# A change to a kernel

A Trainium2 kernel in raw Bass. Each change is traced through the code before it is run; then its result is given, and at the end why.

## The inputs

The reference program's inputs, by name, type and shape:

~~~text
x: float32 [32, 64, 256]
ctx_1024: float32 [32, 1601, 256]
mask_BxSxS2_bk0: bool [32, 64, 1601]
L0_xattn_Wq: float32 [256, 256]
L0_xattn_Wk: float32 [256, 256]
L0_xattn_Wv: float32 [256, 256]
L0_attn_in_proj_w: float32 [1024, 256]
L0_attn_conv_w: float32 [512, 4]
L0_attn_conv_b: float32 [512]
L0_attn_x_proj_w: float32 [33, 512]
L0_attn_A_log: float32 [512, 16]
L0_attn_D_param: float32 [512]
L0_attn_dt_w: float32 [512, 1]
L0_attn_dt_b: float32 [512]
L0_attn_out_w: float32 [256, 512]
L0_attn_ln_g: float32 [512]
L0_attn_ln_b: float32 [512]
L0_ffn_gate_weight: float32 [8, 256]
L0_ffn_shared_gate_up: float32 [1876, 256]
L0_ffn_shared_down: float32 [256, 938]
L0_ffn_experts_gate_up: float32 [8, 1876, 256]
L0_ffn_experts_down: float32 [8, 256, 938]
~~~

## The kernel

This version passes the check below. Parts that the changes do not touch are left out, as marked.

~~~python
from contextlib import ExitStack
import numpy as np
import concourse.bass as bass
from concourse import mybir
F32 = mybir.dt.float32
BF16 = mybir.dt.bfloat16
F16 = mybir.dt.float16
U8 = mybir.dt.uint8
U32 = mybir.dt.uint32
ALU = mybir.AluOpType
ACT = mybir.ActivationFunctionType
AX = mybir.AxisListType
P = 128
BATCH, SEQ, DIM = 32, 64, 256
TOKENS = BATCH * SEQ
TILES = TOKENS // P
HALVES = DIM // P
CTX = 1601
KROWS = CTX // P
KREST = CTX - KROWS * P
KT = KROWS + 1
INNER, STATE, TAPS = 512, 16, 4
Q = INNER // P
CHUNK = 512
CHUNKS = TOKENS // CHUNK
CB = CHUNK // SEQ
PADDED = SEQ + TAPS - 1
EXPERTS, TOPK, FF = 8, 2, 938
FP = 118
FG = 8
SLOTS = 256
SLOT_TILES = TOKENS * TOPK // SLOTS + EXPERTS - 1
# ... lines 33 to 36 left out
        self.sem, self.n = sem, 0
# ... lines 38 to 41 left out
def build(nc, x, ctx_rows, mask_t, wq, wk, wv_t, in_w_t, conv_w, conv_b, bc_w_t, dt_row_t, a_log,
# ... lines 43 to 46 left out
    def sem(name):
        stage_sems.append(nc.alloc_semaphore(name=name))
        return stage_sems[-1]
# ... lines 50 to 53 left out
    def sb(stack, name, shape, dt=F32):
        return stack.enter_context(nc.sbuf_tensor(name, shape, dt))
    with keep:
        xres = sb(keep, "xres", [P, TILES, DIM])
        xnT = sb(keep, "xnT", [P, HALVES, TOKENS])
        ident = sb(keep, "ident", [P, P])
# ... lines 60 to 63 left out
        banks = [keep.enter_context(nc.psum_tensor(f"bank{i}", [P, 512], F32)) for i in range(8)]
        ten_rows = [None]
        xs_rows = nc.dram_tensor("xs_rows", (SLOT_TILES * SLOTS, DIM), F32, kind="Internal").ap()
        ys_rows = nc.dram_tensor("ys_rows", (SLOT_TILES * SLOTS, DIM), F32, kind="Internal").ap()
        def layernorm(tag, stack, before=None):
            xn = sb(stack, f"xn_{tag}", [P, TILES, DIM])
# ... lines 70 to 72 left out
            xn_ready, turned, bank_free = sem(f"xn_ready_{tag}"), sem(f"turned_{tag}"), sem(f"turn_free_{tag}")
            def vector(dve):
                for i in range(TILES):
                    if before:
                        before(dve, i)
                    dve.bn_stats(stats[:, i, :], xres[:, i, :]).then_inc(stats_done, 1)
# ... lines 79 to 82 left out
                dve.reciprocal(rstd[:, :], rstd[:, :]).then_inc(rstd_done, 1)
                dve.wait_ge(rstd_done, 1)
                for i in range(TILES):
                    dve.tensor_scalar(xn[:, i, :], xres[:, i, :], meanvar[:, i, 0:1], rstd[:, i:i + 1],
                                      ALU.subtract, ALU.mult).then_inc(xn_ready, 1)
            def scalar(act):
                act.wait_ge(aggr_done, TILES)
                act.activation(rstd[:, :], meanvar[:, :, 1], ACT.Sqrt, bias=epsc[:, 0:1]).then_inc(std_done, 1)
                for g in range(TILES // 2):
                    act.wait_ge(turned, g + 1)
                    act.copy(xnT[:, :, g * 2 * P:(g + 1) * 2 * P],
                             banks[g % 2][:, :].rearrange("p (h t) -> p h t", h=HALVES)).then_inc(bank_free, 1)
            def tensor(pe):
                for g in range(TILES // 2):
                    pe.wait_ge(xn_ready, 2 * g + 2)
                    if g >= 2:
                        pe.wait_ge(bank_free, g - 1)
                    for h in range(HALVES):
                        for t in range(2):
                            at = (h * 2 + t) * P
                            last = pe.transpose(banks[g % 2][:, at:at + P],
                                                xn[:, 2 * g + t, h * P:(h + 1) * P], ident[:, :])
                    last.then_inc(turned, 1)
# ... lines 106 to 112 stand in the diff
                wk_sb = sb(first, "wk_sb", [P, HALVES, DIM])
                wqk = sb(first, "wqk", [P, HALVES, DIM])
                x_in = [sem(f"x_in{i}") for i in range(4)]
                zero = sb(first, "zero", [P, DIM])
# ... lines 117 to 123 stand in the diff
                with nc.Block() as block:
                    @block.sync
                    def _(sp):
                        for c in range(4):
                            sp.dma_start(xres[:, c * nx:(c + 1) * nx, :],
                                         x[c * nx * P:(c + 1) * nx * P, :].rearrange("(i p) d -> p i d", p=P)
                                         ).then_inc(x_in[c], 16)
                        sp.dma_start(ident[:, :], ident_in).then_inc(ident_in_s, 16)
                        for dst, src in ((wq_sb, wq), (wk_sb, wk), (wv_sb, wv_t)):
                            sp.dma_start(dst[:, :, :], src.rearrange("(h p) d -> p h d", p=P)).then_inc(w_in, 16)
                        sp.wait_ge(zero_set, 1)
                        sp.dma_start(xs_rows.rearrange("(p r) d -> p r d", p=P),
                                     zero[:, :].unsqueeze(1).broadcast_to([P, SLOT_TILES * SLOTS // P, DIM])).then_inc(xs_zeroed, 16)
                        sp.wait_ge(w_in, 48)
                        sp.wait_ge(xs_zeroed, 16)
                    @block.vector
                    def _(dve):
# ... lines 141 to 146 stand in the diff
                        sca(act)
                        for k in range(HALVES):
                            act.wait_ge(wqk_done, k + 1)
                            act.copy(wqk[:, k, :], banks[2 + k][:, 0:DIM]).then_inc(wqk_copied, 1)
# ... lines 151 to 157 stand in the diff
                        pe.wait_ge(w_in, 48)
                        ten(pe)
                        for k in range(HALVES):
                            for h in range(HALVES):
                                mm = pe.matmul(banks[2 + k][:, 0:DIM], wq_sb[:, h, k * P:(k + 1) * P], wk_sb[:, h, :],
                                               start=(h == 0), stop=(h == HALVES - 1))
                            mm.then_inc(wqk_done, 1)
                        pe.wait_ge(wqk_copied, HALVES)
                        pe.wait_ge(ln_copied, TILES // 2)
# ... lines 167 to 386 stand in the diff
            cw = sb(st, "cw", [P, Q, TAPS])
            cb = sb(st, "cb", [P, Q])
            bc_w = sb(st, "bc_w", [P, Q, 2 * STATE])
            dt_row = sb(st, "dt_row", [P, Q, P])
            a_neg = sb(st, "a_neg", [P, Q, STATE])
            dpar = sb(st, "dpar", [P, Q])
            dtw = sb(st, "dtw", [P, Q])
            dtb = sb(st, "dtb", [P, Q])
            out_w = sb(st, "out_w", [P, Q, DIM])
# ... lines 396 to 399 left out
            sel = sb(st, "sel", [6 * STATE, 2 * STATE, P // 2], U32)
# ... lines 401 to 412 left out
            with nc.Block() as block:
                @block.sync
                def _(sp):
                    for dst, src in loads:
                        with nc.allow_non_contiguous_dma("a few small vectors"):
                            sp.dma_start(dst[tuple([slice(None)] * len(dst.shape))], src).then_inc(weights_in, 16)
                    sp.wait_ge(weights_in, 16 * len(loads))
                @block.vector
                def _(dve):
# ... lines 422 to 424 left out
                    for q in range(Q):
                        dve.tensor_scalar(d_diag[:, q, :], ident[:, :], dpar[:, q:q + 1], None, ALU.mult).then_inc(small_set, 1)
                @block.scalar
                def _(act):
                    sca(act)
                    act.wait_ge(weights_in, 16 * len(loads))
                    act.activation(a_neg[:, :, :], a_neg[:, :, :], ACT.Exp).then_inc(a_exp, 1)
                    act.wait_ge(a_exp, 1)
                    act.mul(a_neg[:, :, :], a_neg[:, :, :], -1.0).then_inc(a_done, 1)
# ... lines 434 to 438 left out
            xb = sb(st, "xb", [P, Q, CHUNK])
            sz = sb(st, "sz", [P, Q, CHUNK])
            dt = sb(st, "dt", [P, Q, CHUNK])
            xdt = sb(st, "xdt", [P, Q, CHUNK])
            tmp = sb(st, "tmp", [P, Q, CHUNK])
            tmp2 = sb(st, "tmp2", [P, Q, CHUNK])
            tmp3 = sb(st, "tmp3", [P, Q, CHUNK])
            small = sb(st, "small", [P, Q, CHUNK], U8)
            bc_parts = sb(st, "bc_parts", [6 * STATE, CHUNK], BF16)
            bc_mid = sb(st, "bc_mid", [2 * STATE, CHUNK], BF16)
            bc_rest = sb(st, "bc_rest", [2 * STATE, CHUNK])
# ... lines 450 to 478 left out
            with nc.Block() as block:
                @block.tensor
                def _(pe):
# ... lines 482 to 498 left out
                    def chunk(c, first=False):
                        for k in range(2 * Q):
# ... lines 501 to 507 left out
                            for h in range(HALVES):
                                mm = pe.matmul(banks[b][:, :], in_w[:, h, k * P:(k + 1) * P],
                                               xnT[:, h, bass.ds(c * CHUNK, CHUNK)], start=(h == 0), stop=(h == HALVES - 1))
                            mm.then_inc(in_done[b], 1)
                        pe.wait_ge(in_copied[0], 2 * c + 2)
                        pe.wait_ge(in_copied[1], 2 * c + 2)
                        for q in range(Q):
                            pe.wait_ge(xb_ready, Q * c + q + 1)
                            mm = pe.matmul(banks[0][:, :], dt_row[:, q, :], xb[:, q, :], start=(q == 0), stop=(q == Q - 1))
                        mm.then_inc(dt_done, 1)
                        for q in range(Q):
                            mm = pe.matmul(banks[1][0:2 * STATE, :], bc_w[:, q, :], xb[:, q, :], start=(q == 0), stop=(q == Q - 1))
                        mm.then_inc(bc_done, 1)
# ... lines 521 to 538 left out
                        for q in range(Q):
                            pe.wait_ge(y_copied, Q * c + q + 1)
                            mm = pe.matmul(banks[0][:, :], mean_w[:, :], yc[:, q, :], start=(q == 0), stop=(q == Q - 1))
                        mm.then_inc(mean_done, 1)
                        for q in range(Q):
                            pe.wait_ge(sq_ready, Q * c + q + 1)
                            mm = pe.matmul(banks[1][:, :], mean_w[:, :], sq[:, q, :], start=(q == 0), stop=(q == Q - 1))
                        mm.then_inc(var_done, 1)
                        pe.wait_ge(yfin, Q * c + Q)
                        for t in range(CHUNK // P):
                            if t >= 2:
                                pe.wait_ge(op_added, 4 * c + t - 1)
                            for q in range(Q):
                                mm = pe.matmul(banks[2 + t % 2][:, 0:DIM], yc[:, q, t * P:(t + 1) * P], out_w[:, q, :],
                                               start=(q == 0), stop=(q == Q - 1))
                            mm.then_inc(op_done, 1)
# ... lines 555 to 559 left out
                def _(act):
                    def states(c, j, s, first=False):
# ... lines 562 to 566 left out
                        act.copy(b_sb[s][:, :], BB[s][:, :]).then_inc(b_copied[s], 1)
                        for q in range(Q):
                            if q == 0 and not first:
                                act.wait_ge(h_ready[s], Q * k)
                            act.activation(dA[s][:, q, :, 1:SEQ], dt[:, q, :].rearrange("p (b l) -> p b l", l=SEQ)[:, :, 1:SEQ],
                                           ACT.Exp, scale=a_neg[:, q, bass.ds(n, 1)]).then_inc(dA_ready[s], 1)
                    def chunk(c, first=False):
                        for k in range(2 * Q):
                            b, q = k % 4, k % Q
                            act.wait_ge(in_done[b], 2 * c + k // 4 + 1)
                            if k < Q:
                                if k == 0 and not first:
                                    act.wait_ge(conv_done, Q * c)
                                act.copy(xpad[:, q, :, TAPS - 1:PADDED],
                                         banks[b][:, :].rearrange("p (b l) -> p b l", l=SEQ)).then_inc(in_copied[b], 1)
# ... lines 582 to 624 left out
                def _(dve):
# ... lines 626 to 639 left out
                    def chunk(c, first=False):
# ... lines 641 to 653 left out
                        hi, mid, lo = (bc_parts[2 * STATE * k:2 * STATE * (k + 1), :] for k in range(3))
                        base = 5 * c
# ... lines 656 to 667 left out
                        steps = 7 * c
# ... lines 669 to 698 left out
                        for t in range(CHUNK // P):
                            dve.wait_ge(op_done, 4 * c + t + 1)
                            rows = xres[:, bass.ds(4 * c + t, 1), :].rearrange("p o d -> p (o d)")
# ... lines 702 to 725 left out
        with ExitStack() as st:
            X = EXPERTS
# ... lines 728 to 734 left out
            xh = [sb(st, f"xn_{n}", [P, HALVES, TOKENS], F16) for n in ("hi", "lo")]
            raw = [sb(st, f"raw_gu{h}", [P, 2 * FG * FP]) for h in range(HALVES)] + [sb(st, "raw_down", [FP, FG, DIM])]
            gu = [[sb(st, f"gu_{n}{w}", [P, HALVES, 2 * FG * FP], F16) for n in ("hi", "lo")] for w in range(2)]
            down = [[sb(st, f"down_{n}{w}", [FP, FG, DIM], F16) for n in ("hi", "lo")] for w in range(2)]
# ... lines 739 to 759 left out
            before = sb(small_st, "before", [P, X, TILES])
# ... lines 761 to 777 left out
            with nc.Block() as block:
# ... lines 779 to 797 left out
                def _(pe):
# ... lines 799 to 801 left out
                    for t in range(TILES):
                        for h in range(HALVES):
                            mm = pe.matmul(banks[2][:, t * X:(t + 1) * X], xnT[:, h, t * P:(t + 1) * P],
# ... lines 805 to 895 left out
            xsT = [[sb(st, f"xsT_{n}{p}", [P, HALVES, SLOTS], F16) for n in ("hi", "lo")] for p in range(2)]
            sg = [sb(st, f"sg{b}", [FP, 2, SLOTS]) for b in range(2)]
            h32 = [sb(st, f"h32_{b}", [FP, 2, SLOTS]) for b in range(2)]
            hh = [[sb(st, f"h_{n}{p}", [FP, FG, SLOTS], F16) for n in ("hi", "lo")] for p in range(2)]
# ... lines 900 to 915 left out
            GB, UB, DB, TB = banks[0:2], banks[2:4], banks[4:6], banks[6:8]
# ... lines 917 to 982 left out
                    def wait(semaphore, n):
                        if not (isinstance(n, int) and n <= 0):
                            pe.wait_ge(semaphore, n)
                    def turn(c, p):
                        pe.wait_ge(xs_in[p], 16 * c + 16)
                        wait(xs_lo[p], c)
                        for h in range(HALVES):
                            for t in range(2):
                                at = (h * 2 + t) * P
                                mm = pe.transpose(TB[p][:, at:at + P], xs_in_sb[p][:, t, h * P:(h + 1) * P], ident[:, :])
                        mm.then_inc(xs_turned[p], 1)
# ... lines 994 to 1016 left out
                    def project(m, p, u, w):
                        pe.wait_ge(w_lo[2], u + 1)
                        for b in range(2):
                            pe.wait_ge(h_lo[b], 2 * m + 2)
                        for t in range(2):
                            wait(d_taken[t], m)
                            n = 0
                            for g in range(FG):
                                for wp, hp in PASSES:
                                    mm = pe.matmul(DB[t][:, 0:DIM], hh[p][hp][:, g, t * P:(t + 1) * P], down[w][wp][:, g, :],
                                                   start=(n == 0), stop=(n == 3 * FG - 1))
                                    n += 1
                            mm.then_inc(d_done[t], 1)
# ... lines 1030 to 1040 left out
                    def wait(semaphore, n):
                        if not (isinstance(n, int) and n <= 0):
                            act.wait_ge(semaphore, n)
# ... lines 1044 to 1083 left out
                    def wait(semaphore, n):
                        if not (isinstance(n, int) and n <= 0):
                            dve.wait_ge(semaphore, n)
# ... lines 1087 to 1191 left out
~~~

## The check

Each version is built for the chip and then run in the instruction-level simulator with its race detector on. The run must end, and the outputs must be finite and agree with the reference within bounds. A version can fail by a data race, a semaphore race, a deadlock, NaN or inf, wrong values, a read of memory that it has not written, or a refusal by the build. The simulator fills memory that was never written with NaN and refuses most reads of bytes that still belong to an earlier tile.

## Change 1, to the kernel above

~~~diff
--- before.py
+++ after.py
@@ -106,7 +106,7 @@
             return vector, scalar, tensor, bank_free
         att = ExitStack()
         with att:
-            qkT = sb(att, "qkT", [P, HALVES, TOKENS])
+            qk = [sb(att, f"qk_{n}", [P, HALVES, TOKENS], F16) for n in ("hi", "lo")]
             wv_sb = sb(att, "wv_sb", [P, HALVES, DIM])
             with ExitStack() as first:
                 wq_sb = sb(first, "wq_sb", [P, HALVES, DIM])
@@ -117,7 +117,7 @@
                 zero_set, xs_zeroed = sem("zero_set"), sem("xs_zeroed")
                 ident_in_s, w_in, eps_set = sem("ident_loaded"), sem("attention_weights_loaded"), sem("eps_set")
                 wqk_done, wqk_copied = sem("wqk_done"), sem("wqk_copied")
-                qk_done, qk_copied = sem("qk_done"), sem("qk_copied")
+                qk_done, qk_hi, qk_lo = sem("qk_done"), sem("qk_hi"), sem("qk_lo")
                 nx = TILES // 4
                 vec, sca, ten, ln_copied = layernorm(
                     "a", first, lambda dve, i: dve.wait_ge(x_in[i // nx], 16) if i % nx == 0 else None)
@@ -141,6 +141,11 @@
                         dve.memset(epsc[:, :], EPS).then_inc(eps_set, 1)
                         dve.memset(zero[:, :], 0.0).then_inc(zero_set, 1)
                         vec(dve)
+                        for n in range(HALVES * CHUNKS):
+                            h, c = n % HALVES, n // HALVES
+                            dve.wait_ge(qk_hi, n + 1)
+                            dve.tensor_tensor(qk[1][:, h, c * CHUNK:(c + 1) * CHUNK], banks[4 + n % 4][:, :],
+                                              qk[0][:, h, c * CHUNK:(c + 1) * CHUNK], ALU.subtract).then_inc(qk_lo, 1)
                     @block.scalar
                     def _(act):
                         act.wait_ge(eps_set, 1)
@@ -151,7 +156,7 @@
                         for n in range(HALVES * CHUNKS):
                             h, c = n % HALVES, n // HALVES
                             act.wait_ge(qk_done, n + 1)
-                            act.copy(qkT[:, h, c * CHUNK:(c + 1) * CHUNK], banks[4 + n % 4][:, :]).then_inc(qk_copied, 1)
+                            act.copy(qk[0][:, h, c * CHUNK:(c + 1) * CHUNK], banks[4 + n % 4][:, :]).then_inc(qk_hi, 1)
                     @block.tensor
                     def _(pe):
                         pe.wait_ge(ident_in_s, 16)
@@ -167,220 +172,309 @@
                         for n in range(HALVES * CHUNKS):
                             h, c = n % HALVES, n // HALVES
                             if n >= 4:
-                                pe.wait_ge(qk_copied, n - 3)
+                                pe.wait_ge(qk_lo, n - 3)
                             for k in range(HALVES):
                                 mm = pe.matmul(banks[4 + n % 4][:, :], wqk[:, k, h * P:(h + 1) * P],
                                                xnT[:, k, c * CHUNK:(c + 1) * CHUNK],
                                                start=(k == 0), stop=(k == HALVES - 1))
                             mm.then_inc(qk_done, 1)
             with ExitStack() as st:
-                ctx_sb = [sb(st, f"ctx{s}", [P, KT, DIM]) for s in range(2)]
-                ctxT = [sb(st, f"ctxT{s}", [P, KT * HALVES, P]) for s in range(2)]
-                mask_words = [sb(st, f"mask{s}", [P, KT, SEQ // 4], U32) for s in range(2)]
+                RAW, NAT, TWO = 2, 4, 2
+                raw = [sb(st, f"ctx_raw{n}", [P, KT, DIM]) for n in range(RAW)]
+                nat = [[sb(st, f"ctx_{x}{n}", [P, KT, DIM], F16) for x in ("hi", "lo")] for n in range(NAT)]
+                ctxT = [sb(st, f"ctxT{n}", [P, KT * HALVES, 2, P], F16) for n in range(TWO)]
+                mask_words = [sb(st, f"mask{n}", [P, KT, SEQ // 4], U32) for n in range(NAT)]
                 mask_sb = [m[:, :, :].bitcast(U8) for m in mask_words]
-                sc = [sb(st, f"scores{s}", [P, KT, SEQ]) for s in range(2)]
-                rowmax = [sb(st, f"rowmax{s}", [P, KT]) for s in range(2)]
-                rowsum = [sb(st, f"rowsum{s}", [P, KT]) for s in range(2)]
-                rowinv = [sb(st, f"rowinv{s}", [P, KT]) for s in range(2)]
+                sc = [sb(st, f"scores{n}", [P, KT, SEQ]) for n in range(TWO)]
+                pr = [[sb(st, f"probs_{x}{n}", [P, KT, SEQ], F16) for x in ("hi", "lo")] for n in range(TWO)]
+                rowmax = [sb(st, f"rowmax{n}", [P, KT]) for n in range(TWO)]
+                rowsum = [sb(st, f"rowsum{n}", [P, KT]) for n in range(TWO)]
+                rowinv = [sb(st, f"rowinv{n}", [P, KT]) for n in range(TWO)]
                 fill = sb(st, "fill", [P, KT, SEQ])
-                pcT = sb(st, "pcT", [P, HALVES, P])
+                ident16 = sb(st, "ident16", [P, P], F16)
+                pcT = [sb(st, f"pcT{n}", [P, HALVES, P]) for n in range(TWO)]
+                SB, TB, PB, OB = banks[0:2], banks[2:6], banks[6], banks[7]
+                TB16 = [t[:, :].bitcast(F16) for t in TB]
+                ident16_set = sem("ident16_set")
                 own_turn = sem("own_turn")
                 cleared, fill_set = sem("padding_cleared"), sem("fill_set")
-                ctx_in = [sem(f"ctx_in{s}") for s in range(2)]
-                turned = [sem(f"ctx_turned{b}") for b in range(2)]
-                turn_free = [sem(f"turn_bank_free{b}") for b in range(2)]
-                s_done = [sem(f"scores_done{s}") for s in range(2)]
-                s_copied = [sem(f"scores_copied{s}") for s in range(2)]
-                s_masked = [sem(f"scores_masked{s}") for s in range(2)]
-                s_max = [sem(f"scores_max{s}") for s in range(2)]
-                s_shift = [sem(f"scores_shifted{s}") for s in range(2)]
-                s_exp = [sem(f"scores_exp{s}") for s in range(2)]
-                s_sum = [sem(f"scores_sum{s}") for s in range(2)]
-                s_inv = [sem(f"scores_inverse{s}") for s in range(2)]
-                p_ready = [sem(f"probs_ready{s}") for s in range(2)]
+                ctx_in = [sem(f"ctx_in{n}") for n in range(RAW)]
+                nat_hi_b, nat_hi_a = sem("ctx_hi_b"), sem("ctx_hi_a")
+                nat_lo_b, nat_lo_a = sem("ctx_lo_b"), sem("ctx_lo_a")
+                turned = sem("ctx_turned")
+                ev_act, ev_dve = sem("turned_copied_act"), sem("turned_copied_dve")
+                s_done, s_copied, s_masked = sem("scores_done"), sem("scores_copied"), sem("scores_masked")
+                s_max, s_shift, s_exp = sem("scores_max"), sem("scores_shifted"), sem("scores_exp")
+                s_sum, s_inv, p_full = sem("scores_sum"), sem("scores_inverse"), sem("probs_full")
+                p_hi, p_lo = sem("probs_hi"), sem("probs_lo")
                 pv_done, pv_copied = sem("pv_done"), sem("pv_copied")
                 o_done, o_added = sem("attention_out_done"), sem("attention_out_added")
-                GROUPS = [list(range(g, min(g + 4, KT * HALVES))) for g in range(0, KT * HALVES, 4)]
+                BLOCKS = KT * HALVES * 2
+                PER = 8
+                GROUPS = [(g, min(g + PER, BLOCKS)) for g in range(0, BLOCKS, PER)]
                 NG = len(GROUPS)
+                BY_ACT = (2, 5)
+                BY_DVE = tuple(g for g in range(NG) if g not in BY_ACT)
                 PARTS = [(0, 7), (7, KT)]
-                PAIRS = BATCH // 2
+                A, B = (0, 6), (6, KT)
+                P_SCALE = 4096.0
+                def wait(engine, semaphore, n):
+                    if not (isinstance(n, int) and n <= 0):
+                        engine.wait_ge(semaphore, n)
+                def steps(engine, step):
+                    head, tail = 2, BATCH - 2
+                    for k in range(-2, head):
+                        step(0, 0, k)
+                    with engine.Fori(0, (tail - head) // NAT) as j:
+                        for c in range(NAT):
+                            step(NAT * j, NAT // 2 * j, head + c)
+                    for k in range(tail, BATCH + 1):
+                        step(0, 0, k)
+                def exists(base, c):
+                    return not isinstance(base, int) or 0 <= c < BATCH
+                def copied(engine, base, c, g):
+                    while g < 0:
+                        g, c = g + NG, c - 1
+                    by, s_ = (BY_ACT, ev_act) if g in BY_ACT else (BY_DVE, ev_dve)
+                    wait(engine, s_, base * len(by) + c * len(by) + by.index(g) + 1 if exists(base, c) else 0)
                 with nc.Block() as block:
                     @block.sync
                     def _(sp):
-                        sp.wait_ge(cleared, 4)
-                        def load(i, s):
-                            base = (2 * i + s) * CTX
-                            rows, rest = bass.ds(base, KROWS * P), bass.ds(base + KROWS * P, KREST)
-                            sp.dma_start(ctx_sb[s][:, 0:KROWS, :],
-                                         ctx_rows[rows, :].rearrange("(p t) d -> p t d", t=KROWS)).then_inc(ctx_in[s], 16)
-                            sp.dma_start(mask_words[s][:, 0:KROWS, :],
-                                         mask_t[rows, :].rearrange("(p t) q -> p t q", t=KROWS)).then_inc(ctx_in[s], 16)
-                            sp.dma_start(ctx_sb[s][0:KREST, KROWS, :], ctx_rows[rest, :]).then_inc(ctx_in[s], 16)
-                            sp.dma_start(mask_words[s][0:KREST, KROWS, :], mask_t[rest, :]).then_inc(ctx_in[s], 16)
-                        load(0, 0)
-                        load(0, 1)
-                        with sp.Fori(1, PAIRS) as i:
-                            for s in range(2):
-                                sp.wait_ge(pv_done, 2 * i + s - 1)
-                                sp.wait_ge(s_masked[s], 2 * i)
-                                load(i, s)
+                        def load(base, c):
+                            n, m = c % RAW, c % NAT
+                            first = (base + c) * CTX
+                            rows, rest = bass.ds(first, KROWS * P), bass.ds(first + KROWS * P, KREST)
+                            wait(sp, nat_lo_a, base + c - 1)
+                            wait(sp, nat_lo_b, base + c - 1)
+                            sp.dma_start(raw[n][:, 0:KROWS, :],
+                                         ctx_rows[rows, :].rearrange("(p t) d -> p t d", t=KROWS)).then_inc(ctx_in[n], 16)
+                            sp.dma_start(mask_words[m][:, 0:KROWS, :],
+                                         mask_t[rows, :].rearrange("(p t) q -> p t q", t=KROWS)).then_inc(ctx_in[n], 16)
+                            sp.dma_start(raw[n][0:KREST, KROWS, :], ctx_rows[rest, :]).then_inc(ctx_in[n], 16)
+                            sp.dma_start(mask_words[m][0:KREST, KROWS, :], mask_t[rest, :]).then_inc(ctx_in[n], 16)
+                        sp.wait_ge(cleared, RAW + NAT)
+                        for b in range(NAT):
+                            load(0, b)
+                        with sp.Fori(0, BATCH // NAT - 1) as j:
+                            for c in range(NAT):
+                                load(NAT * j, NAT + c)
                     @block.vector
                     def _(dve):
-                        for s in range(2):
-                            dve.memset(ctx_sb[s][:, KROWS, :], 0.0).then_inc(cleared, 1)
-                            dve.memset(mask_words[s][:, KROWS, :], 0).then_inc(cleared, 1)
+                        for n in range(RAW):
+                            dve.memset(raw[n][:, KROWS, :], 0.0).then_inc(cleared, 1)
+                        for n in range(NAT):
+                            dve.memset(mask_words[n][:, KROWS, :], 0).then_inc(cleared, 1)
                         dve.memset(fill[:, :, :], 1e-9).then_inc(fill_set, 1)
+                        dve.tensor_copy(ident16[:, :], ident[:, :]).then_inc(ident16_set, 1)
                         dve.wait_ge(fill_set, 1)
-                        def softmax(i, s):
-                            for n, (a, b) in enumerate(PARTS):
-                                k = 2 * i + n + 1
-                                view = sc[s][:, a:b, :]
-                                if n == 0:
-                                    dve.wait_ge(ctx_in[s], 64 * i + 64)
-                                dve.wait_ge(s_copied[s], k)
-                                dve.sem_inc(own_turn, 1)
-                                dve.copy_predicated(view, mask_sb[s][:, a:b, :], fill[:, a:b, :]).then_inc(s_masked[s], 1)
-                                dve.wait_ge(s_masked[s], k)
-                                dve.tensor_reduce(rowmax[s][:, a:b], view, AX.X, ALU.max).then_inc(s_max[s], 1)
-                            for n, (a, b) in enumerate(PARTS):
-                                k = 2 * i + n + 1
-                                view = sc[s][:, a:b, :]
-                                dve.wait_ge(s_exp[s], k)
-                                dve.tensor_reduce(rowsum[s][:, a:b], view, AX.X, ALU.add).then_inc(s_sum[s], 1)
-                                dve.wait_ge(s_sum[s], k)
-                                dve.reciprocal(rowinv[s][:, a:b], rowsum[s][:, a:b]).then_inc(s_inv[s], 1)
-                                dve.wait_ge(s_inv[s], k)
-                                dve.tensor_tensor(view, view, rowinv[s][:, a:b].unsqueeze(2).broadcast_to([P, b - a, SEQ]),
-                                                  ALU.mult).then_inc(p_ready[s], 1)
-                        def add_out(i):
-                            dve.wait_ge(o_done, i + 1)
-                            dve.tensor_tensor(xres[:, bass.ds(i, 1), :].rearrange("p o d -> p (o d)"),
-                                              xres[:, bass.ds(i, 1), :].rearrange("p o d -> p (o d)"),
-                                              banks[7][:, 0:DIM], ALU.add).then_inc(o_added, 1)
-                        softmax(0, 0)
-                        with dve.Fori(0, PAIRS - 1) as i:
-                            softmax(i, 1)
-                            softmax(i + 1, 0)
-                            add_out(i)
-                        softmax(PAIRS - 1, 1)
-                        add_out(PAIRS - 1)
+                        def mask_max(base, c, n):
+                            a, b = PARTS[n]
+                            k = 2 * base + 2 * c + n + 1
+                            view = sc[c % TWO][:, a:b, :]
+                            dve.wait_ge(s_copied, k)
+                            dve.sem_inc(own_turn, 1)
+                            dve.copy_predicated(view, mask_sb[c % NAT][:, a:b, :], fill[:, a:b, :]).then_inc(s_masked, 1)
+                            dve.wait_ge(s_masked, k)
+                            dve.tensor_reduce(rowmax[c % TWO][:, a:b], view, AX.X, ALU.max).then_inc(s_max, 1)
+                        def sums(base, c, n):
+                            a, b = PARTS[n]
+                            k = 2 * base + 2 * c + n + 1
+                            dve.wait_ge(s_exp, k)
+                            dve.tensor_reduce(rowsum[c % TWO][:, a:b], sc[c % TWO][:, a:b, :], AX.X, ALU.add).then_inc(s_sum, 1)
+                            dve.wait_ge(s_sum, k)
+                            dve.reciprocal(rowinv[c % TWO][:, a:b], rowsum[c % TWO][:, a:b]).then_inc(s_inv, 1)
+                        def low(base, c, n):
+                            a, b = PARTS[n]
+                            dve.wait_ge(p_hi, 2 * base + 2 * c + n + 1)
+                            dve.scalar_tensor_tensor(pr[c % TWO][1][:, a:b, :], sc[c % TWO][:, a:b, :], P_SCALE,
+                                                     pr[c % TWO][0][:, a:b, :], ALU.mult, ALU.subtract).then_inc(p_lo, 1)
+                        def turned_out(base, c, groups):
+                            for g in groups:
+                                a, b = GROUPS[g]
+                                if g == 0:
+                                    wait(dve, s_done, 2 * base + 2 * c - 2)
+                                dve.wait_ge(turned, NG * base + NG * c + g + 1)
+                                dve.tensor_copy(ctxT[c % TWO][:, a // 2:b // 2, :, :],
+                                                TB16[(NG * c + g) % 4][:, 0:(b - a) * P]
+                                                .rearrange("p (b x k) -> p b x k", x=2, k=P)).then_inc(ev_dve, 1)
+                        def step(base, half, c):
+                            if exists(base, c):
+                                dve.wait_ge(ctx_in[c % RAW], 64 * half + 64 * (c // 2) + 64)
+                                mask_max(base, c, 0)
+                                mask_max(base, c, 1)
+                            if exists(base, c + 1):
+                                turned_out(base, c + 1, (0, 1))
+                            if exists(base, c):
+                                sums(base, c, 0)
+                            if exists(base, c + 1):
+                                turned_out(base, c + 1, (3,))
+                            if exists(base, c):
+                                sums(base, c, 1)
+                            if exists(base, c + 1):
+                                turned_out(base, c + 1, (4,))
+                            if exists(base, c + 2):
+                                d = c + 2
+                                a, b = B
+                                dve.wait_ge(nat_hi_b, base + d + 1)
+                                dve.tensor_tensor(nat[d % NAT][1][:, a:b, :], raw[d % RAW][:, a:b, :], nat[d % NAT][0][:, a:b, :],
+                                                  ALU.subtract).then_inc(nat_lo_b, 1)
+                            if exists(base, c + 1):
+                                turned_out(base, c + 1, (6,))
+                            if exists(base, c):
+                                low(base, c, 0)
+                                low(base, c, 1)
+                            if c % 2 == 0 and exists(base, c - 2):
+                                i = half + c // 2 - 1
+                                dve.wait_ge(o_done, i + 1)
+                                rows = xres[:, bass.ds(i, 1), :].rearrange("p o d -> p (o d)")
+                                dve.tensor_tensor(rows, rows, OB[:, 0:DIM], ALU.add).then_inc(o_added, 1)
+                        steps(dve, step)
+                        i = BATCH // 2 - 1
+                        dve.wait_ge(o_done, i + 1)
+                        dve.tensor_tensor(xres[:, i, :], xres[:, i, :], OB[:, 0:DIM], ALU.add).then_inc(o_added, 1)
                     @block.gpsimd
                     def _(pool):
-                        def shift(i, s):
-                            for n, (a, b) in enumerate(PARTS):
-                                k = 2 * i + n + 1
-                                view = sc[s][:, a:b, :]
-                                pool.wait_ge(s_max[s], k)
-                                pool.tensor_tensor(view, view, rowmax[s][:, a:b].unsqueeze(2).broadcast_to([P, b - a, SEQ]),
-                                                   ALU.subtract).then_inc(s_shift[s], 1)
-                        with pool.Fori(0, PAIRS) as i:
-                            shift(i, 0)
-                            shift(i, 1)
+                        def shift(base, c, n):
+                            a, b = PARTS[n]
+                            view = sc[c % TWO][:, a:b, :]
+                            pool.wait_ge(s_max, 2 * base + 2 * c + n + 1)
+                            pool.tensor_tensor(view, view, rowmax[c % TWO][:, a:b].unsqueeze(2).broadcast_to([P, b - a, SEQ]),
+                                               ALU.subtract).then_inc(s_shift, 1)
+                        def normalize(base, c, n):
+                            a, b = PARTS[n]
+                            view = sc[c % TWO][:, a:b, :]
+                            pool.wait_ge(s_inv, 2 * base + 2 * c + n + 1)
+                            pool.tensor_tensor(view, view, rowinv[c % TWO][:, a:b].unsqueeze(2).broadcast_to([P, b - a, SEQ]),
+                                               ALU.mult).then_inc(p_full, 1)
+                        def step(base, half, c):
+                            if exists(base, c):
+                                shift(base, c, 0)
+                                shift(base, c, 1)
+                                normalize(base, c, 0)
+                                normalize(base, c, 1)
+                            if exists(base, c + 2):
+                                d = c + 2
+                                a, b = A
+                                pool.wait_ge(nat_hi_a, base + d + 1)
+                                pool.tensor_tensor(nat[d % NAT][1][:, a:b, :], raw[d % RAW][:, a:b, :], nat[d % NAT][0][:, a:b, :],
+                                                   ALU.subtract).then_inc(nat_lo_a, 1)
+                        steps(pool, step)
                     @block.scalar
                     def _(act):
-                        def turn_out(i, s):
-                            for g, blocks in enumerate(GROUPS):
-                                n = s * NG + g
-                                act.wait_ge(turned[n % 2], NG * i + n // 2 + 1)
-                                act.copy(ctxT[s][:, blocks[0]:blocks[-1] + 1, :],
-                                         banks[n % 2][:, 0:len(blocks) * P].rearrange("p (b k) -> p b k", k=P)
-                                         ).then_inc(turn_free[n % 2], 1)
-                        def copy_scores(i, s, first=False):
-                            for n, (a, b) in enumerate(PARTS):
-                                k = 2 * i + n + 1
-                                act.wait_ge(s_done[s], k)
-                                if n == 0 and not first:
-                                    act.wait_ge(pv_done, 2 * i + s - 1)
-                                act.mul(sc[s][:, a:b, :], banks[2 + 2 * s + n][:, 0:(b - a) * SEQ]
-                                        .rearrange("p (t q) -> p t q", q=SEQ), DIM ** -0.5).then_inc(s_copied[s], 1)
-                        def exps(i, s):
-                            for n, (a, b) in enumerate(PARTS):
-                                k = 2 * i + n + 1
-                                view = sc[s][:, a:b, :]
-                                act.wait_ge(s_shift[s], k)
-                                act.activation(view, view, ACT.Exp).then_inc(s_exp[s], 1)
-                        def pv_out(i, s, first=False):
-                            act.wait_ge(pv_done, 2 * i + s + 1)
-                            if s == 0 and not first:
-                                act.wait_ge(o_done, i)
-                            act.copy(pcT[:, :, s * SEQ:(s + 1) * SEQ],
-                                     banks[6][:, 0:HALVES * SEQ].rearrange("p (h q) -> p h q", q=SEQ)
-                                     ).then_inc(pv_copied, 1)
-                        def pair(i, first=False, last=False):
-                            exps(i, 0)
-                            turn_out(i, 1)
-                            copy_scores(i, 1, first)
-                            pv_out(i, 0, first)
-                            exps(i, 1)
-                            if not last:
-                                turn_out(i + 1, 0)
-                                copy_scores(i + 1, 0)
-                            pv_out(i, 1)
-                        turn_out(0, 0)
-                        copy_scores(0, 0, first=True)
-                        pair(0, first=True)
-                        with act.Fori(1, PAIRS - 1) as i:
-                            pair(i)
-                        pair(PAIRS - 1, last=True)
+                        def copy_scores(base, c, n):
+                            a, b = PARTS[n]
+                            act.wait_ge(s_done, 2 * base + 2 * c + n + 1)
+                            wait(act, p_lo, 2 * base + 2 * c - 2)
+                            act.mul(sc[c % TWO][:, a:b, :], SB[n][:, 0:(b - a) * SEQ]
+                                    .rearrange("p (t q) -> p t q", q=SEQ), DIM ** -0.5).then_inc(s_copied, 1)
+                        def exps(base, c, n):
+                            a, b = PARTS[n]
+                            view = sc[c % TWO][:, a:b, :]
+                            act.wait_ge(s_shift, 2 * base + 2 * c + n + 1)
+                            act.activation(view, view, ACT.Exp).then_inc(s_exp, 1)
+                        def high(base, c, n):
+                            a, b = PARTS[n]
+                            act.wait_ge(p_full, 2 * base + 2 * c + n + 1)
+                            wait(act, pv_done, base + c - 1)
+                            act.mul(pr[c % TWO][0][:, a:b, :], sc[c % TWO][:, a:b, :], P_SCALE).then_inc(p_hi, 1)
+                        def rows_hi(base, half, c, tiles, done):
+                            a, b = tiles
+                            act.wait_ge(ctx_in[c % RAW], 64 * half + 64 * (c // 2) + 64)
+                            wait(act, pv_done, base + c - 3)
+                            act.copy(nat[c % NAT][0][:, a:b, :], raw[c % RAW][:, a:b, :]).then_inc(done, 1)
+                        def turned_out(base, c, g):
+                            a, b = GROUPS[g]
+                            act.wait_ge(turned, NG * base + NG * c + g + 1)
+                            act.copy(ctxT[c % TWO][:, a // 2:b // 2, :, :], TB16[(NG * c + g) % 4][:, 0:(b - a) * P]
+                                     .rearrange("p (b x k) -> p b x k", x=2, k=P)).then_inc(ev_act, 1)
+                        def step(base, half, c):
+                            if exists(base, c):
+                                copy_scores(base, c, 0)
+                                copy_scores(base, c, 1)
+                            if exists(base, c + 2):
+                                rows_hi(base, half, c + 2, B, nat_hi_b)
+                            if exists(base, c):
+                                exps(base, c, 0)
+                            if exists(base, c + 1):
+                                turned_out(base, c + 1, 2)
+                            if exists(base, c):
+                                exps(base, c, 1)
+                            if exists(base, c + 1):
+                                turned_out(base, c + 1, 5)
+                            if exists(base, c + 2):
+                                rows_hi(base, half, c + 2, A, nat_hi_a)
+                            if exists(base, c):
+                                high(base, c, 0)
+                                high(base, c, 1)
+                            if exists(base, c - 1):
+                                d = c - 1
+                                pair = half + d // 2
+                                act.wait_ge(pv_done, base + d + 1)
+                                if d % 2 == 0:
+                                    wait(act, o_done, pair - 1)
+                                act.mul(pcT[d // 2 % TWO][:, :, d % 2 * SEQ:(d % 2 + 1) * SEQ],
+                                        PB[:, 0:HALVES * SEQ].rearrange("p (h q) -> p h q", q=SEQ),
+                                        1.0 / P_SCALE).then_inc(pv_copied, 1)
+                        steps(act, step)
                     @block.tensor
                     def _(pe):
-                        def turn(i, s, first=False):
-                            pe.wait_ge(ctx_in[s], 64 * i + 64)
-                            for g, blocks in enumerate(GROUPS):
-                                n = s * NG + g
-                                if not (first and n < 2):
-                                    pe.wait_ge(turn_free[n % 2], NG * i + n // 2)
-                                for at, blk in enumerate(blocks):
-                                    t, h = blk // HALVES, blk % HALVES
-                                    mm = pe.transpose(banks[n % 2][:, at * P:(at + 1) * P],
-                                                      ctx_sb[s][:, t, h * P:(h + 1) * P], ident[:, :])
-                                mm.then_inc(turned[n % 2], 1)
-                        def scores(i, s, first=False):
-                            for n in (s * NG + NG - 1, s * NG + NG - 2):
-                                pe.wait_ge(turn_free[n % 2], NG * i + n // 2 + 1)
-                            if not first:
-                                pe.wait_ge(s_copied[s], 2 * i)
+                        PASSES = ((0, 0), (0, 1), (1, 0))
+                        def scores(base, c):
+                            copied(pe, base, c, NG - 1)
+                            copied(pe, base, c, BY_ACT[-1])
+                            wait(pe, s_copied, 2 * base + 2 * c)
                             for n, (a, b) in enumerate(PARTS):
                                 for t in range(a, b):
+                                    i = 0
                                     for h in range(HALVES):
-                                        mm = pe.matmul(banks[2 + 2 * s + n][:, (t - a) * SEQ:(t - a + 1) * SEQ],
-                                                       ctxT[s][:, t * HALVES + h, :],
-                                                       qkT[:, h, bass.ds((2 * i + s) * SEQ, SEQ)],
-                                                       start=(h == 0), stop=(h == HALVES - 1))
-                                mm.then_inc(s_done[s], 1)
-                        def weigh(i, s, first=False):
-                            pe.wait_ge(p_ready[s], 2 * i + 2)
-                            if not (first and s == 0):
-                                pe.wait_ge(pv_copied, 2 * i + s)
+                                        for cp, qp in PASSES:
+                                            mm = pe.matmul(SB[n][:, (t - a) * SEQ:(t - a + 1) * SEQ],
+                                                           ctxT[c % TWO][:, t * HALVES + h, cp, :],
+                                                           qk[qp][:, h, bass.ds((base + c) * SEQ, SEQ)],
+                                                           start=(i == 0), stop=(i == 3 * HALVES - 1))
+                                            i += 1
+                                mm.then_inc(s_done, 1)
+                        def turn(base, c):
+                            pe.wait_ge(nat_lo_a, base + c + 1)
+                            for g, (a, b) in enumerate(GROUPS):
+                                if a // 4 >= B[0] or b // 4 >= B[0]:
+                                    pe.wait_ge(nat_lo_b, base + c + 1)
+                                copied(pe, base, c, g - 4)
+                                for i in range(a, b):
+                                    t, h, x = i // 4, i // 2 % 2, i % 2
+                                    mm = pe.transpose(TB16[(NG * c + g) % 4][:, (i - a) * P:(i - a + 1) * P],
+                                                      nat[c % NAT][x][:, t, h * P:(h + 1) * P], ident16[:, :])
+                                mm.then_inc(turned, 1)
+                        def weigh(base, c):
+                            pe.wait_ge(p_lo, 2 * base + 2 * c + 2)
+                            wait(pe, pv_copied, base + c)
                             for h in range(HALVES):
+                                i = 0
                                 for t in range(KT):
-                                    mm = pe.matmul(banks[6][:, h * SEQ:(h + 1) * SEQ], ctx_sb[s][:, t, h * P:(h + 1) * P],
-                                                   sc[s][:, t, :], start=(t == 0), stop=(t == KT - 1))
+                                    for cp, pp in PASSES:
+                                        mm = pe.matmul(PB[:, h * SEQ:(h + 1) * SEQ], nat[c % NAT][cp][:, t, h * P:(h + 1) * P],
+                                                       pr[c % TWO][pp][:, t, :], start=(i == 0), stop=(i == 3 * KT - 1))
+                                        i += 1
                             mm.then_inc(pv_done, 1)
-                        def project(i, first=False):
+                        def project(i, n):
                             pe.wait_ge(pv_copied, 2 * i + 2)
-                            if not first:
-                                pe.wait_ge(o_added, i)
+                            wait(pe, o_added, i)
                             for h in range(HALVES):
-                                mm = pe.matmul(banks[7][:, 0:DIM], pcT[:, h, :], wv_sb[:, h, :],
+                                mm = pe.matmul(OB[:, 0:DIM], pcT[n][:, h, :], wv_sb[:, h, :],
                                                start=(h == 0), stop=(h == HALVES - 1))
                             mm.then_inc(o_done, 1)
-                        def pair(i, first=False, last=False):
-                            turn(i, 1, first)
-                            scores(i, 1, first)
-                            weigh(i, 0, first)
-                            if not last:
-                                turn(i + 1, 0)
-                                scores(i + 1, 0)
-                            weigh(i, 1)
-                            project(i, first)
-                        pe.wait_ge(fill_set, 1)
-                        turn(0, 0, first=True)
-                        scores(0, 0, first=True)
-                        pair(0, first=True)
-                        with pe.Fori(1, PAIRS - 1) as i:
-                            pair(i)
-                        pair(PAIRS - 1, last=True)
+                        def step(base, half, c):
+                            if c % 2 == 1 and exists(base, c - 3):
+                                project(half + c // 2 - 1, (c // 2 - 1) % TWO)
+                            if exists(base, c):
+                                scores(base, c)
+                            if exists(base, c + 1):
+                                turn(base, c + 1)
+                            if exists(base, c - 1):
+                                weigh(base, c - 1)
+                        pe.wait_ge(ident16_set, 1)
+                        steps(pe, step)
+                        project(BATCH // 2 - 1, (BATCH // 2 - 1) % TWO)
         end_of_stage()
         with ExitStack() as st:
             in_w = sb(st, "in_w", [P, HALVES, 2 * INNER])
~~~

### Trace

1. The diff, hunk by hunk.
   - qkT becomes qk hi/lo, both F16.
   - qk_copied becomes qk_hi and qk_lo.
   - Vector gains a subtraction reading banks 4..7 and writing qk[1].
   - Scalar writes qk[0], and the PE reuse wait moves to qk_lo.
   - The attention block is rewritten. It has raw x2, nat hi/lo x4, ctxT x2 with hi/lo, masks x4, and scores and probabilities x2. SB is banks 0-1, TB banks 2-5, PB bank 6 and OB bank 7.
   - All engines now run through `steps`, one batch per step. The last pair is finished after `steps` by PE and Vector.

2. qk stage. HALVES*CHUNKS = 8. For n=4, PE waits `qk_lo >= 1`, the Vector read of bank 4, which itself waited for `qk_hi >= 1`, the Scalar read. At n=7 it waits 4, for bank 7. Scalar and Vector never hold one bank together, because Vector starts on bank n after Scalar's copy of n has completed. The operands are one PSUM fp32 and one SBUF F16, with the output in SBUF, which is legal for Vector.

3. Space, with KT=13. In bytes: raw 26624, nat 53248, ctxT 26624, masks 3328, scores 6656, probabilities 6656, fill 3328, pcT 2048, ident16 256, row statistics 312. That is about 129080. Adding qk 16384, wv 2048, xres and xnT 32768 and ident 512 gives about 181 KB, far under roughly 208 KiB. A TB group holds 8*128 F16 = 2048 bytes, exactly one bank.

4. Trip arithmetic. `steps` runs k=-2..1, then j=0..6 with c=2..5 (batches 2..29), then k=30,31,32. Base 4j keeps c%2 and c%4 slots correct, and NG*4j is a multiple of 4, so TB[(7c+g)%4] also holds.

5. Could the loads overwrite live data? load(4) waits `nat_lo_a`, `nat_lo_b >= 3`, so batches 0..2 are split, and raw[0] last held batch 2. mask[0] held batch 0. The nat_lo_b increment for batch 2 is issued in Vector step 0 after both mask_max(0) parts, each of which waited on s_masked. Both buffers are free. `cleared` receives 2+4 = 6 increments and the wait is RAW+NAT = 6.

6. Is ctx_in shared by two loads in flight? load(c+2) waits for the split of batch c, which followed the full `ctx_in` count of load c. No later load can fill an earlier threshold.

7. TB eviction. PE group g of batch c waits through `copied(pe, base, c, g - 4)`. For c=1, g=0 this is group 3 of batch 0, in BY_DVE at index 2, so ev_dve >= 3. For g=6 it is group 2 on Scalar, ev_act >= 3. Each engine's eviction counter follows its own group order. scores(c) waits for group 6 (Vector) and group 5 (Scalar). ctxT reuse is guarded by `s_done >= 2c-2` on Vector. Scalar's group 2 of batch c+1 comes after its copy_scores(c), which waited for s_done of batch c. These close.

8. Scores and probabilities. copy_scores(c) waits `p_lo >= 2c-2`, the two parts of batch c-2. High waits `pv_done >= c-1`, so weigh(c-2) has finished with pr[c%2]. Low waits p_hi, which also covers pool's normalize. rows_hi(c) waits `pv_done >= c-3`, so weigh(c-4) has released nat[c%4]. Reciprocal follows a wait on s_sum, and the row maximum follows a wait on s_masked.

9. Does Vector deadlock at step 2, where it waits `o_done >= 1` while PE runs project(0) only at step 3? PE step 2 needs turned_out(3) groups 0, 1 and 2. Vector issues 0 and 1 before its add, and Scalar issues 2. project(0) needs pv_copied >= 2, Scalar's last action of step 2, after high(2), whose sums Vector has already done. PE therefore reaches project(0) and Vector is released.

10. Which output tiles are added, and how often? Vector has `if c % 2 == 0 and exists(base, c - 2)` with `i = half + c // 2 - 1`.
   - c=2 gives i=0.
   - In the loop, c=2 and c=4 give 2j and 2j+1; j=6 gives 12 and 13.
   - The tail: c=30 gives i=14. At c=32, exists(0, 30) is true and i=15.
   - So steps alone performs sixteen additions, tiles 0..15.

11. After `steps(dve, step)` comes `i = BATCH // 2 - 1`, again 15, with `dve.wait_ge(o_done, i + 1)` and another `dve.tensor_tensor(xres[:, i, :], xres[:, i, :], OB[:, 0:DIM], ALU.add)`. PE projects at c=3,5,...,31, i.e. i=0..14, then once more for 15. That is sixteen o_done increments in all. Both Vector waits for 16 are met by the same final projection. OB is unchanged between them, so tile 15 becomes xres + 2*attention.

12. Is the pair of additions ordered? The step-32 addition writes xres tile 15 and increments o_added. The next Vector data instruction reads and writes that same tile. The only wait between them is on o_done, already 16 and incremented only by PE. No wait on `o_added >= 16` exists on Vector, and PE's last project waits only for 15. The Trainium skill's Vector engine page says that the pipeline drain does not make a same-engine read-after-write safe and that AWS's compiler treats one as needing a semaphore. This code places such waits elsewhere, as in `dve.wait_ge(s_sum, k)` before the reciprocal. The second addition may read stale bytes of tile 15, an unordered read after write.

13. Is there an earlier fault of the same sort? Earlier additions touch distinct tiles. OB reuse by PE is guarded by `wait(pe, o_added, i)`. PB is guarded by pv_copied. pcT is guarded by `o_done >= pair-1`. None precedes the final pair.

14. Weighing. The duplicated last addition breaks the version in two ways. Its values for tile 15 are wrong even in strict order, and its two read-modify-writes of xres[:, 15, :] have no wait joining them. The unordered access is met during the attention block, before any output can be compared, so a data race is the expected first failure. Wrong values are the alternative if the detector takes queue order between Vector instructions as enough.

Verdict before the run: it fails with a data race (chance of passing: 3 in 100).

### Result

The version failed with a data race.

~~~text
RaceCondition: Single-core race (core 0)
READ(xres) without proper synchronization with prior op WRITE(xres) which is DVE instruction #595, but this READ is only synchronized with DVE instructions through #594.
Prior Instruction I-841 : DVE TensorTensor wait:S[attention_out_done]>=16 out=[dt.float32@xres_set+3840:[[4096, 128], [1, 256]]] in=[dt.float32@xres_set+3840:[[4096, 128], [1, 256]], dt.float32@bank7_set:[[512, 128], [1, 256]]] op=AluOpType.add  update:S[attention_out_added]++1
Current Instruction I-843 : DVE TensorTensor wait:S[attention_out_done]>=16 out=[dt.float32@xres_set+3840:[[4096, 128], [1, 256]]] in=[dt.float32@xres_set+3840:[[4096, 128], [1, 256]], dt.float32@bank7_set:[[512, 128], [1, 256]]] op=AluOpType.add  update:S[attention_out_added]++1
~~~

## Trying a fix

Steps 11 and 12 found it: I-841 is the step-32 addition, I-843 the copy after `steps`. Both wait for `attention_out_done` 16, and #595 remains unawaited. Tile 15 needs one addition; dropping the copy cures both race and doubled value, which a wait would not.

~~~diff
--- before.py
+++ after.py
@@ -330,7 +330,4 @@
                                 dve.tensor_tensor(rows, rows, OB[:, 0:DIM], ALU.add).then_inc(o_added, 1)
                         steps(dve, step)
-                        i = BATCH // 2 - 1
-                        dve.wait_ge(o_done, i + 1)
-                        dve.tensor_tensor(xres[:, i, :], xres[:, i, :], OB[:, 0:DIM], ALU.add).then_inc(o_added, 1)
                     @block.gpsimd
                     def _(pool):
~~~

The step at c=32 still adds tile 15 after the sixteenth projection, so each tile is added once and `o_added` ends at 16. The last projection waits only for 15, so no waiter loses an increment. The remaining risk is a fault in later stages or in the F16 split values that the race hid; those later stages are unchanged by the diff, which makes a pass likely. Chance of passing: 93 in 100.

The patched version passed the check.

The run confirms that one addition per tile clears the race and that the outputs agree with the reference; the patched version was not run on a chip. The patch cures the fault: it removes the seventeenth addition instead of ordering it, and gives up nothing of the change. The other place to mend is the condition `exists(base, c - 2)` in `step`: kept from passing at c=32, it would leave tile 15 to the final addition.

## Why change 1 failed

The deciding rule is that a Vector instruction that reads what an earlier Vector instruction wrote needs a wait or an explicit drain between them, since program order does not supply it, nor, as the Trainium skill's Vector engine page says, does the automatic pipeline drain. Before the change `add_out` ran once per pair, so every addition had a tile of its own. A chip would be harmed too: in strict order tile 15 gets the attention output twice, and only elements read stale would escape that. The chip outcome is not run.

The trace in hindsight. The verdict was right. Step 10 decided it by counting sixteen additions inside `steps`, step 11 found the seventeenth, and step 12 found that nothing orders the two. One sentence of step 1 is false: it says that all engines run through `steps`, but the sync engine has its own loop, `with sp.Fori(0, BATCH // NAT - 1) as j:`, and only Vector, GpSimd, Scalar and PE call `steps`. Step 5 treats the loads by their own waits, so the slip does not touch the verdict. The message settles the doubt in step 14 about whether queue order suffices for the detector: it does not. The patched version ran to its end, which agrees with step 9's finding of no deadlock. The doubled value of tile 15 was not observed in the failing version, where the race stopped the run first.

To carry over. When a software-pipelined loop gets a longer tail and keeps an epilogue, list the indices handled by head, loop, tail and epilogue and compare their number with the producer's increments. A Vector instruction that reads what an earlier Vector instruction wrote, as a repeated in-place update does, also needs a wait that proves the earlier one complete, or an explicit drain, between them.
